# A change to a kernel

A Trainium2 kernel in raw Bass. Each change is traced through the code before it is run; then its result is given, and at the end why.

## The inputs

From the reference program:

~~~python
kernel_name = 'mk_decoder_postln_d1_seqx_r4_3a9f37'
~~~

The reference program's inputs, by name, type and shape:

~~~text
x: float32 [4, 512, 512]
ctx_2048: float32 [4, 512, 512]
L0_attn_Wq: float32 [512, 512]
L0_attn_Wkv_down: float32 [512, 128]
L0_attn_Wk_up: float32 [128, 512]
L0_attn_Wv_up: float32 [128, 512]
L0_xattn_W_qkv: float32 [1536, 512]
L0_xattn_W_o: float32 [512, 512]
L0_xattn_beta_q: float32 []
L0_xattn_beta_k: float32 []
L0_xattn_gate: float32 []
L0_xattn_log_tau: float32 []
L0_ffn_Wg: float32 [8, 512, 512]
L0_ffn_Wu: float32 [8, 512, 512]
L0_ffn_Wd: float32 [8, 512, 512]
L0_ffn_Ga: float32 [2, 512, 64]
L0_ffn_Gb: float32 [2, 64, 512]
L0_ffn_Ua: float32 [2, 512, 64]
L0_ffn_Ub: float32 [2, 64, 512]
L0_ffn_Da: float32 [2, 512, 64]
L0_ffn_Db: float32 [2, 64, 512]
L0_ffn_Wr: float32 [512, 8]
L0_ffn_temperature: float32 [1]
~~~

## The kernel

This version passes the check below. Parts that the changes do not touch are left out, as marked.

~~~python
import math
from contextlib import ExitStack
import numpy as np
import concourse.bass as bass
from concourse import mybir
from concourse.alu_op_type import AluOpType as ALU
ACT = mybir.ActivationFunctionType
AX = mybir.AxisListType.X
F32 = mybir.dt.float32
F16 = mybir.dt.float16
BF16 = mybir.dt.bfloat16
P = 128
B, S, D = 4, 512, 512
H, HD, NOPE = 16, 32, 8
ROPE = HD - NOPE
LAT = 128
E, F, R = 8, 512, 64
NL = 2
TOPK = 54
TT = S // P
DT = D // P
FT = F // P
N = B * S
NT = N // P
EPS = 1e-5
NEG = -1.0e30
SX = 16.0
SW = 64.0
SQ = 4.0
SV = 16.0
SP = 1024.0
SM = 64.0
SNM = 64.0
G = 4
# ... lines 35 to 37 left out
for _t in range(TT):
# ... lines 39 to 47 left out
        A_SEQ += [("pv", _h - 1)]
A_SEQ += [("pv", H - 1)]
# ... lines 50 to 65 stand in the diff
        C_SEQ += [(x, _c, f) for f in range(FT) for x in ("g", "u")]
    if _c:
        C_SEQ += [("d", _c - 1, t) for t in range(TT)]
C_AT = {u: n for n, u in enumerate(C_SEQ)}
# ... lines 70 to 74 left out
class Chain:
    def __init__(self, eng, sem, base=0):
        self.eng, self.sem, self.base, self.n = eng, sem, base, 0
    def link(self, ins, wait=None):
        self.n += 1
        ins.then_inc(self.sem, 1)
        (wait or self.eng.wait_ge)(self.sem, self.base + self.n)
def decoder(nc, a):
    ctx = ExitStack()
    def sem(name):
        return ctx.enter_context(nc.semaphore(name))
    def sb(stack, name, shape, dt=F32):
        return stack.enter_context(nc.sbuf_tensor(name, shape, dt))
    with ctx:
        banks = ctx.enter_context(nc.psum_tensor("banks", [P, 8, 512], F32))
        max_ps = banks[:, 0:3, :].rearrange("p b n -> p (b n)")
        st_ps = banks[:, 3:6, :].rearrange("p b n -> p (b n)")
        resid = sb(ctx, "resid", [P, NT, D])
        identf = sb(ctx, "identf", [P, P])
        ident16 = sb(ctx, "ident16", [P, P], F16)
        identb = sb(ctx, "identb", [P, P], BF16)
        eps = sb(ctx, "eps", [P, 1])
        negc = sb(ctx, "negc", [P, 1])
        stats = sb(ctx, "stats", [P, TT, 6])
        mv = sb(ctx, "mv", [P, TT, 2])
        lnv = sb(ctx, "lnv", [P, TT])
        rstd = sb(ctx, "rstd", [P, TT])
        nwt = sb(ctx, "nwt", [P, TT])
        coef = sb(ctx, "coef", [P, 8])
        wr_raw = sb(ctx, "wr_raw", [P, DT, E])
        wr16 = sb(ctx, "wr16", [P, DT, 2 * E], F16)
# ... lines 106 to 109 left out
        xT = sb(sa, "xT", [P, 2, DT, S], F16)
        cT = sb(sa, "cT", [P, 2, S], F16)
# ... lines 112 to 138 left out
        raw_ku = raw_osb[:, 512:1024]
        raw_vu = raw_osb[:, 1024:1536]
# ... lines 141 to 159 stand in the diff
        tm = sb(ca, "tm", [P, 512])
        ex = sb(ca, "ex", [P, 2, 512])
        attf = sb(ca, "attf", [P, 2, 512])
        attT = sb(ca, "attT", [P, 2, 2, 4, P], F16)
        ca.close()
        w16 = sb(ctx, "w16", [P, 2, 3, 2, 4, 512], F16)
# ... lines 166 to 175 stand in the diff
        w_loaded = sem("w_loaded")
        consts = sem("consts")
# ... lines 178 to 207 left out
        ctx_loaded = sem("ctx_loaded")
        bw_hi = sem("bw_hi")
        bw_lo = sem("bw_lo")
# ... lines 211 to 219 stand in the diff
        b_step = sem("b_step")
        b_var = sem("b_var")
        b_ln = sem("b_ln")
        b_rstd = sem("b_rstd")
        x2_written = sem("x2_written")
        x1_fetched = sem("x1_fetched")
        x2_kept = sem("x2_kept")
        stage_loaded = [sem(f"stage{m}_loaded") for m in range(3)]
        lora_loaded = sem("lora_loaded")
        la_turned = sem("la_turned")
# ... lines 230 to 235 stand in the diff
        wr_step = sem("wr_step")
        logits_ready = sem("logits_ready")
# ... lines 238 to 257 left out
        def wait_a_free(eng, b, u):
            n = A_AT[u]
            eng.wait_ge(a_drained[n % 2], b * A_PER[n % 2] + n // 2)
        def a_bank(u):
# ... lines 262 to 278 stand in the diff
            eng.wait_ge(c_ready, e * C_N + (C_AT[u] + 1))
        def wait_c_free(eng, e, u):
            n = C_AT[u]
            eng.wait_ge(c_drained[n % 8], e * (C_N // 8) + n // 8)
# ... lines 283 to 286 left out
        WN = ["Wg", "Wu", "Wd"]
        block = ctx.enter_context(nc.Block())
        @block.sync
        def _(sp):
# ... lines 291 to 310 left out
            sp.dma_start(raw_o[:, :, :], a["W_o"].rearrange("(t p) n -> p t n", p=P)).then_inc(b_loaded, 16)
            def load_x1(b):
                sp.dma_start(x1row[:, :, :], resid[:, bass.ds(b * TT, TT), :]).then_inc(x1_fetched, 16)
            def load_context(b):
# ... lines 315 to 328 stand in the diff
                    if n:
# ... lines 330 to 339 stand in the diff
                    sp.dma_start(stage[:, m], a[WN[m]][e + 1].rearrange("(t p) n -> p t n", p=P)).then_inc(stage_loaded[m], 16)
            y = a["y"].rearrange("(c t p) d -> c p t d", p=P, t=TT)
            for c in range(B):
                sp.wait_ge(y_ready, c + 1)
                sp.dma_start(y[c], resid[:, c * TT:(c + 1) * TT, :]).then_inc(y_stored, 16)
# ... lines 345 to 350 stand in the diff
            pool.memset(mask_kq[:, :], 0.0).then_inc(consts, 1)
            pool.memset(sel[:, :, :], 0.0).then_inc(consts, 1)
            pool.memset(eps[:, :], EPS).then_inc(consts, 1)
# ... lines 354 to 367 left out
            with pool.Fori(0, B) as b:
                for u in range(2 * TT):
# ... lines 370 to 380 left out
                    nc.gpsimd.tensor_tensor(rows[:, u % 2, :, half:HD], turn_b[:, :, :, 1], turn_b[:, :, :, 0],
                                            ALU.add).then_inc(roped, 1)
                for h in range(H):
# ... lines 384 to 389 stand in the diff
                    c, f = n // FT, n % FT
                    nc.gpsimd.tensor_tensor(mid16[:, c % 2, 1, f, :], midf[:, n % 2, :], mid16[:, c % 2, 0, f, :],
                                            ALU.subtract).then_inc(mid_lo, 1)
        @block.tensor
        def _(pe):
            def three(out, l, r, n, done=None):
                for i in range(n):
                    for j, (x, y) in enumerate(((0, 0), (0, 1), (1, 0))):
                        mm = nc.tensor.matmul(out, l(x, i), r(y, i), start=(i == 0 and j == 0),
                                              stop=(i == n - 1 and j == 2))
                if done is not None:
                    mm.then_inc(done, 1)
                return mm
# ... lines 403 to 504 left out
            for d in range(DT):
                if d:
                    pe.wait_ge(wo_drained, d)
                for t in range(4):
                    mm = nc.tensor.transpose(banks[:, 0, t * P:(t + 1) * P], raw_o[:, t, d * P:(d + 1) * P], identf[:, :])
# ... lines 510 to 578 stand in the diff
                out = banks[:, 7, t * 16:(t + 1) * 16]
                for i in range(DT):
                    for x in range(2):
# ... lines 582 to 604 stand in the diff
                    cs = slice(c * 512, (c + 1) * 512)
                    for f in range(FT):
                        for m, name in enumerate("gu"):
# ... lines 608 to 631 left out
        def _(act):
            def scaled(out, in_, scale):
                return nc.scalar.activation(out, in_, ACT.Copy, scale=scale)
# ... lines 635 to 641 left out
            with act.Fori(0, B) as b:
# ... lines 643 to 674 left out
                def exps(h):
# ... lines 676 to 682 left out
                    nc.scalar.activation(pf[:, h % 2, :], st_ps[:, 0:TRI], ACT.Exp,
                                         scale=1.0 / (SQ * SQ * math.sqrt(HD))).then_inc(exp_done, 1)
# ... lines 685 to 701 left out
                nc.scalar.activation(lnv[:, :], mv[:, :, 1], ACT.Ln, bias=eps[:, 0:1]).then_inc(ln_done, 1)
                act.wait_ge(ln_done, b + 1)
                nc.scalar.activation(rstd[:, :], lnv[:, :], ACT.Exp, scale=-0.5).then_inc(rstd_ready, 1)
# ... lines 705 to 710 stand in the diff
            for d in range(DT):
# ... lines 712 to 769 stand in the diff
            act.wait_ge(r_step, 2)
            nc.scalar.activation(rt[:, 3], rt[:, 2], ACT.Sigmoid).then_inc(r_act, 1)
            act.wait_ge(r_act, 2)
            nc.scalar.activation(rt[:, 4], rt[:, 3], ACT.Abs, bias=negc[:, 0:1]).then_inc(r_act, 1)
# ... lines 774 to 796 stand in the diff
                for c in range(B):
# ... lines 798 to 820 left out
        def _(dve):
            ts_, tt_, stt = nc.vector.tensor_scalar, nc.vector.tensor_tensor, nc.vector.scalar_tensor_tensor
            def low(out, src, hi, scale):
                return stt(out=out, in0=src, scalar=scale, in1=hi, op0=ALU.mult, op1=ALU.subtract)
# ... lines 825 to 833 left out
            def wait_apart(signal, value):
                dve.wait_ge(signal, value)
                dve.sem_inc(passed, 1)
            def refine(chain, n0, n1):
                y, t, v = rstd[:, n0:n1], nwt[:, n0:n1], mv[:, n0:n1, 1]
                chain.link(tt_(t, y, y, ALU.mult))
                chain.link(stt(out=t, in0=v, scalar=EPS, in1=t, op0=ALU.add, op1=ALU.mult))
                chain.link(ts_(t, t, -0.5, 1.5, ALU.mult, ALU.add))
                chain.link(tt_(y, y, t, ALU.mult))
            with dve.Fori(0, B) as b:
                def split(u, out, hi, scale, view=lambda x: x):
                    dve.wait_ge(a_hi, b * len(A_HI) + (A_HI.index(u) + 1))
                    low(out, view(a_bank(u)), hi, scale).then_inc(a_drained[a_slot(u)], 1)
# ... lines 847 to 921 left out
                for t in range(TT):
                    row = resid[:, b * TT + t, :]
# ... lines 924 to 929 left out
            chain.link(ts_(coef[:, 6:7], coef[:, 4:5], -1.0, 1.0, ALU.mult, ALU.add))
            chain.link(tt_(coef[:, 6:7], coef[:, 6:7], coef[:, 2:3], ALU.mult))
            chain.link(stt(out=coef[:, 6:7], in0=coef[:, 4:5], scalar=coef[:, 1:2], in1=coef[:, 6:7], op0=ALU.mult, op1=ALU.add))
# ... lines 933 to 938 stand in the diff
                wqw[:, 0].rearrange("p t n -> p (t n)"), SW).then_inc(bw_lo, 1)
# ... lines 940 to 1022 stand in the diff
            tt3 = rt[:, 2]
            dve_tmp = rt[:, 7]
            tt_(dve_tmp, rt[:, 0], rt[:, 1], ALU.add).then_inc(wr_step, 1)
# ... lines 1026 to 1041 left out
            for pick in range(2):
# ... lines 1043 to 1046 left out
                for sh in (1, 2, 4):
                    chain.link(tt_(dst[:, :, sh:E], src[:, :, sh:E], src[:, :, 0:E - sh], ALU.add))
                    chain.link(nc.vector.tensor_copy(dst[:, :, 0:sh], src[:, :, 0:sh]))
                    src, dst = dst, src
# ... lines 1051 to 1063 left out
            chain.link(tt_(w, w, msk, ALU.add))
            chain.link(nc.vector.tensor_reduce(wsum, w, AX, ALU.add))
            chain.link(ts_(wsum, wsum, 1e-8, None, ALU.max))
# ... lines 1067 to 1092 stand in the diff
                def hidden(c):
                    for f in range(FT):
# ... lines 1095 to 1105 left out
                def add(c):
                    for t in range(TT):
                        u = ("d", c, t)
                        wait_c_filled(dve, e, u)
                        row = resid[:, c * TT + t, :]
                        stt(out=row, in0=c_bank(u), scalar=wt[:, c * TT + t, bass.ds(e, 1)], in1=row,
                            op0=ALU.mult, op1=ALU.add).then_inc(c_drained[C_AT[u] % 8], 1)
                for c in range(B + 1):
                    if c < B:
# ... lines 1115 to 1120 stand in the diff
                    for m in range(3):
                        low_w((pair * 2 + par) + 2, par, m)
            for par in range(2):
                expert(E - 2 + par, par)
            chain = Chain(dve, f_step)
            for c in range(B):
                for t in range(TT):
                    wait_c_drained(dve, E - 1, ("d", c, t))
                    row = resid[:, c * TT + t, :]
# ... lines 1130 to 1137 left out
                for t in range(TT):
                    row = resid[:, c * TT + t, :]
                    ins = ts_(row, row, mv[:, t, 0:1], rstd[:, t:t + 1], ALU.subtract, ALU.mult)
                    if t < TT - 1:
                        chain.link(ins)
# ... lines 1143 to 1153 stand in the diff
    emb = np.arange(S, dtype=np.float32)[:, None] * freqs[None, :].astype(np.float32)
    c, s = np.cos(emb), np.sin(emb)
    both = np.stack([np.stack([c, s], -1), np.stack([s, c], -1)])
# ... lines 1157 to 1180 left out
~~~

## The check

Each version is built for the chip and then run in the instruction-level simulator with its race detector on. The run must end, and the outputs must be finite and agree with the reference within bounds. A version can fail by a data race, a semaphore race, a deadlock, NaN or inf, wrong values, a read of memory that it has not written, or a refusal by the build. The simulator fills memory that was never written with NaN and refuses most reads of bytes that still belong to an earlier tile.

## Change 1, to the kernel above

~~~diff
--- before.py
+++ after.py
@@ -50,16 +50,29 @@
 A_AT = {u: n for n, u in enumerate(A_SEQ)}
 A_N = len(A_SEQ)
 A_PER = [(A_N + 1) // 2, A_N // 2]
-B_SEQ = [("cT", d) for d in range(DT)] + [("A", d) for d in range(DT)] + [("CW", n) for n in range(4)]
-B_SEQ += [("xT", 0), ("xT", 1), ("sc", 0), ("xT", 2), ("sc", 1), ("xT", 3), ("sc", 2), ("sc", 3)]
-for _t in range(TT):
-    B_SEQ += [("aT", _t), ("out", _t)]
-    if _t:
-        B_SEQ += [("x2", _t - 1)]
-B_SEQ += [("x2", TT - 1)]
-B_AT = {u: n for n, u in enumerate(B_SEQ)}
-B_N = len(B_SEQ)
-assert B_N % 8 == 0
+B_BODY = [("aT", 0), ("cT", 0), ("cT", 1), ("out", 0), ("cT", 2), ("cT", 3), ("top", 1), ("norm", 0),
+          ("A", 0), ("A", 1), ("A", 2), ("aT", 1), ("out", 1), ("A", 3), ("xT", 0), ("xT", 1), ("top", 2), ("norm", 1),
+          ("sc", 0), ("aT", 2), ("out", 2), ("top", 3), ("norm", 2), ("xT", 2), ("sc", 1), ("aT", 3), ("out", 3),
+          ("sc", 2), ("xT", 3), ("norm", 3), ("first", 0), ("sc", 3), ("CW", 0), ("CW", 1), ("ln", 0), ("CW", 2), ("CW", 3),
+          ("x2", 0), ("x2", 1), ("x2", 2), ("x2", 3)]
+B_FIRST = [(k, t) for k in ("cT", "A") for t in range(4)]
+B_FIRST += [("xT", 0), ("xT", 1), ("sc", 0), ("xT", 2), ("sc", 1), ("xT", 3), ("sc", 2), ("sc", 3), ("first", 0)]
+B_FIRST += [("CW", t) for t in range(4)]
+B_LAST = [("aT", 0), ("out", 0), ("lr", 0), ("top", 1), ("norm", 0), ("aT", 1), ("out", 1), ("lr", 1), ("top", 2),
+          ("norm", 1), ("aT", 2), ("out", 2), ("lr", 2), ("top", 3), ("norm", 2), ("aT", 3), ("out", 3), ("lr", 3), ("norm", 3),
+          ("lr", 4), ("ln", 0), ("x2", 0), ("x2", 1), ("x2", 2), ("x2", 3), ("lr", 5)]
+B_BANK = {"aT": (0, 1, 0, 1), "out": (2, 3, 2, 3), "x2": (0, 1, 2, 3), "cT": (4, 5, 6, 7), "A": (4, 5, 6, 7),
+          "CW": (4, 5, 6, 7), "xT": (4, 5, 4, 5), "sc": (6, 7, 6, 7)}
+B_NEXT = ("cT", "A", "CW", "xT", "sc")
+def bank_before(seq, n, earlier):
+    at = lambda u: B_BANK[u[0]][u[1]] if u[0] in B_BANK else None
+    for m in range(n - 1, -1, -1):
+        if at(seq[m]) == at(seq[n]):
+            return seq[m], False
+    for u in reversed(earlier):
+        if at(u) == at(seq[n]):
+            return u, True
+    return None, False
 C_SEQ = []
 for _c in range(B + 1):
     if _c < B:
@@ -141,19 +154,23 @@
         sa.close()
         x2T = sb(ctx, "x2T", [P, 2, DT, N], F16)
         stage = sb(ctx, "stage", [P, 3, 4, 512])
+        la_raw = sb(ctx, "la_raw", [P, 4, R])
+        lb_raw = sb(ctx, "lb_raw", [R, 512])
+        laT = sb(ctx, "laT", [R, 2, 512], F16)
+        lb16 = sb(ctx, "lb16", [R, 2, 512], F16)
+        fold = sb(ctx, "fold", [P, 2, 512])
         ca = ctx.enter_context(ExitStack())
         c_raw = sb(ca, "c_raw", [P, 4, D])
         cxT = sb(ca, "cxT", [P, 2, DT, 512], F16)
         wqw = sb(ca, "wqw", [P, 2, 4, D], F16)
         woT = sb(ca, "woT", [P, 2, DT, D], F16)
-        raw_q = sb(ca, "raw_q", [P, 4, D])
-        raw_o = sb(ca, "raw_o", [P, 4, D])
         kq = sb(ca, "kq", [P, 2, DT, 512], F16)
         cw = sb(ca, "cw", [P, 2, 4, D], F16)
         x1row = sb(ca, "x1row", [P, TT, D])
         x2row = sb(ca, "x2row", [P, TT, D])
         x1T = sb(ca, "x1T", [P, 2, 2, DT, P], F16)
         tsc = sb(ca, "tsc", [P, 4, 512])
+        raw_q, raw_o = x2row, tsc
         wk = sb(ca, "wk", [P, 2, 512])
         top8 = sb(ca, "top8", [P, 7, 8])
         small = sb(ca, "small", [P, 2, 4])
@@ -166,10 +183,6 @@
         mid16 = sb(ctx, "mid16", [P, 2, 2, FT, 512], F16)
         sil = sb(ctx, "sil", [P, 2, 512])
         midf = sb(ctx, "midf", [P, 2, 512])
-        la_raw = sb(ctx, "la_raw", [P, 4, R])
-        lb_raw = sb(ctx, "lb_raw", [R, 512])
-        laT = sb(ctx, "laT", [R, 2, 512], F16)
-        lb16 = sb(ctx, "lb16", [R, 2, 512], F16)
         rt = sb(ctx, "rt", [P, 14, NT, E])
         rs1 = sb(ctx, "rs1", [P, 8, NT])
         wt = sb(ctx, "wt", [P, NT, E])
@@ -211,9 +224,9 @@
         wo_ready = sem("wo_ready")
         wo_hi = sem("wo_hi")
         wo_drained = sem("wo_drained")
-        b_ready = sem("b_ready")
-        b_hi = sem("b_hi")
-        b_drained = [sem(f"b_bank{k}_drained") for k in range(8)]
+        b_ready = {k: sem(f"b_{k}_ready") for k in B_BANK}
+        b_hi = {k: sem(f"b_{k}_hi") for k in B_BANK}
+        b_drained = {k: sem(f"b_{k}_drained") for k in B_BANK}
         top_step = sem("top_step")
         ex_ready = sem("ex_ready")
         att_ready = sem("att_ready")
@@ -230,6 +243,7 @@
         lora_hi = sem("lora_hi")
         lora_lo = sem("lora_lo")
         lora_mm = sem("lora_mm")
+        lora_out = sem("lora_out")
         lora_added = sem("lora_added")
         e_hi = sem("e_hi")
         e_lo = sem("e_lo")
@@ -262,17 +276,11 @@
             return banks[:, 6 + a_slot(u), :]
         A_HI = [("xT", d) for d in range(DT)] + [("c",)] + [("v", t) for t in range(TT)]
         def b_bank(u):
-            return banks[:, B_AT[u] % 8, :]
-        def wait_b_filled(eng, b, u):
-            eng.wait_ge(b_ready, b * B_N + (B_AT[u] + 1))
-        def wait_b_drained(eng, b, u):
-            n = B_AT[u]
-            eng.wait_ge(b_drained[n % 8], b * (B_N // 8) + (n // 8 + 1))
-        def wait_b_free(eng, b, u):
-            n = B_AT[u]
-            eng.wait_ge(b_drained[n % 8], b * (B_N // 8) + n // 8)
-        B_SPLIT = [u for u in B_SEQ if u[0] not in ("sc", "out")]
-        B_HI = {u: n for n, u in enumerate(B_SPLIT)}
+            return banks[:, B_BANK[u[0]][u[1]], :]
+        def count(b, u):
+            return b * 4 + (u[1] + 1)
+        def upto(b, u):
+            return b * 4 + (u[1] + 1 + FREE)
         def c_bank(u):
             return banks[:, C_AT[u] % 8, :]
         def wait_c_filled(eng, e, u):
@@ -315,14 +323,13 @@
                 sp.dma_start(c_raw[:, :, :], a["ctx"][b].rearrange("(t p) d -> p t d", p=P)).then_inc(ctx_loaded, 16)
             load_context(0)
             load_x1(0)
-            with sp.Fori(0, B - 1) as b:
-                wait_b_filled(sp, b, ("cT", DT - 1))
-                load_context(b + 1)
-                sp.wait_ge(b_var, b * TT + TT)
-                load_x1(b + 1)
             for m in range(3):
                 sp.dma_start(stage[:, m], a[WN[m]][0].rearrange("(t p) n -> p t n", p=P)).then_inc(stage_loaded[m], 16)
-            sp.wait_ge(x2_kept, 16 * B)
+            with sp.Fori(0, B - 1) as b:
+                sp.wait_ge(b_ready["cT"], upto(b, ("cT", 3)))
+                load_context(b + 1)
+                sp.wait_ge(b_ready["xT"], upto(b, ("xT", 3)))
+                load_x1(b + 1)
             for e in range(NL):
                 for m in range(3):
                     n = 3 * e + m
@@ -330,10 +337,9 @@
                         sp.wait_ge(lora_lo, 2 * n)
                     sp.dma_start(la_raw[:, :, :], a[LORA[m][0]][e].rearrange("(t p) r -> p t r", p=P)).then_inc(lora_loaded, 16)
                     sp.dma_start(lb_raw[:, :], a[LORA[m][1]][e]).then_inc(lora_loaded, 16)
-                if e == 0:
-                    for m in range(3):
-                        sp.wait_ge(e_lo, m + 1)
-                        sp.dma_start(stage[:, m], a[WN[m]][1].rearrange("(t p) n -> p t n", p=P)).then_inc(stage_loaded[m], 16)
+                    if 1 <= n <= 3:
+                        sp.wait_ge(e_lo, n)
+                        sp.dma_start(stage[:, n - 1], a[WN[n - 1]][1].rearrange("(t p) n -> p t n", p=P)).then_inc(stage_loaded[n - 1], 16)
             with sp.Fori(1, E - 1) as e:
                 for m in range(3):
                     sp.wait_ge(e_lo, e * 3 + (m + 1))
@@ -345,6 +351,8 @@
             sp.wait_ge(y_stored, 16 * B)
         @block.gpsimd
         def _(pool):
+            for s in [att_ready, x2_kept] + [d[k] for d in (b_ready, b_drained) for k in B_BANK]:
+                pool.sem_inc(s, FREE)
             for t in (identf, ident16, identb):
                 pool.memset(t[:, :], 0.0).then_inc(consts, 1)
             pool.memset(mask_qk[:, :], 0.0).then_inc(consts, 1)
@@ -384,6 +392,12 @@
                     pool.wait_ge(p_hi, b * H + (h + 1))
                     nc.gpsimd.tensor_tensor(plo[:, h % 2, 0:POOL_COLS], pf[:, h % 2, 0:POOL_COLS],
                                             phi[:, h % 2, 0:POOL_COLS], ALU.subtract).then_inc(p_lo_pool, 1)
+            for n in range(2 * 3 * TT):
+                m, t = n // TT % 3, n % TT
+                if t == 0:
+                    pool.wait_ge(stage_loaded[m], 16 * (n // (3 * TT) + 1))
+                pool.wait_ge(lora_out, n + 1)
+                nc.gpsimd.tensor_tensor(stage[:, m, t, :], stage[:, m, t, :], fold[:, n % 2, :], ALU.add).then_inc(lora_added, 1)
             with pool.Fori(0, E) as e:
                 for n in range(B * FT):
                     pool.wait_ge(mid_hi, e * (B * FT) + (n + 1))
@@ -510,69 +524,74 @@
                 mm.then_inc(wo_ready, 1)
             pe.wait_ge(wo_drained, DT)
             pe.wait_ge(bw_lo, 1)
-            with pe.Fori(0, B) as b:
-                pe.wait_ge(ctx_loaded, b * 16 + 16)
-                for d in range(DT):
-                    u = ("cT", d)
-                    wait_b_free(pe, b, u)
-                    for t in range(4):
-                        mm = nc.tensor.transpose(b_bank(u)[:, t * P:(t + 1) * P], c_raw[:, t, d * P:(d + 1) * P], identf[:, :])
-                    mm.then_inc(b_ready, 1)
-                for d in range(DT):
-                    wait_b_drained(pe, b, ("cT", d))
-                for d in range(DT):
-                    wait_b_free(pe, b, ("A", d))
-                    three(b_bank(("A", d)), lambda x, i: wqw[:, x, i, d * P:(d + 1) * P], lambda y, i: cxT[:, y, i, :], 4, b_ready)
+            def low_rank(n):
+                pe.wait_ge(lora_loaded, 32 * (n + 1))
+                if n:
+                    pe.wait_ge(lora_lo, 2 * n)
                 for t in range(4):
-                    wait_b_free(pe, b, ("CW", t))
-                    three(b_bank(("CW", t)), lambda x, i: cxT[:, x, i, t * P:(t + 1) * P], lambda y, i: woT[:, y, i, :], 4, b_ready)
-                def turn_x(t, name, src):
-                    u = (name, t)
-                    wait_b_free(pe, b, u)
-                    for d in range(DT):
-                        mm = nc.tensor.transpose(b_bank(u)[:, d * P:(d + 1) * P], src(d), identf[:, :])
-                    mm.then_inc(b_ready, 1)
-                def scores(t):
-                    u = ("sc", t)
-                    wait_b_drained(pe, b, ("xT", t))
-                    if t == 0:
-                        for d in range(DT):
-                            wait_b_drained(pe, b, ("A", d))
-                    wait_b_free(pe, b, u)
-                    three(b_bank(u), lambda x, i: x1T[:, t % 2, x, i, :], lambda y, i: kq[:, y, i, :], DT, b_ready)
-                def weighted(t):
-                    pe.wait_ge(att_ready, b * TT + (t + 1))
-                    turn_x(t, "aT", lambda n: attf[:, t % 2, n * P:(n + 1) * P])
-                    wait_b_drained(pe, b, ("aT", t))
-                    if t == 0:
-                        for n in range(4):
-                            wait_b_drained(pe, b, ("CW", n))
-                    u = ("out", t)
-                    wait_b_free(pe, b, u)
-                    three(b_bank(u), lambda x, i: attT[:, t % 2, x, i, :], lambda y, i: cw[:, y, i, :], 4, b_ready)
-                def turn_x2(t):
-                    pe.wait_ge(x2_written, b * TT + (t + 1))
-                    turn_x(t, "x2", lambda d: x2row[:, t, d * P:(d + 1) * P])
-                def turn_x1(t):
-                    turn_x(t, "xT", lambda d: x1row[:, t, d * P:(d + 1) * P])
-                pe.wait_ge(x1_fetched, b * 16 + 16)
-                turn_x1(0)
-                turn_x1(1)
-                scores(0)
-                turn_x1(2)
-                scores(1)
-                turn_x1(3)
-                scores(2)
-                scores(3)
-                for t in range(TT):
-                    weighted(t)
-                    if t:
-                        turn_x2(t - 1)
-                turn_x2(TT - 1)
-            for t in range(TT):
-                wait_b_drained(pe, B - 1, ("x2", t))
-            for t in range(8):
-                pe.wait_ge(b_drained[t], B * (B_N // 8))
+                    mm = nc.tensor.transpose(banks[0:R, 4, t * P:(t + 1) * P], la_raw[:, t, :], identf[:, :])
+                mm.then_inc(la_turned, 1)
+                pe.wait_ge(lora_lo, 2 * (n + 1))
+                for t in range(4):
+                    ts = slice(t * P, (t + 1) * P)
+                    if 4 * n + t >= 3:
+                        pe.wait_ge(lora_out, 4 * n + t - 2)
+                    three(banks[:, 5 + (4 * n + t) % 3, :], lambda x, i: laT[:, x, ts], lambda y, i: lb16[:, y, :], 1, lora_mm)
+            def cross(seq, b, nxt, earlier):
+                for n, (k, t) in enumerate(seq):
+                    u = (k, t)
+                    own = nxt if k in B_NEXT else b
+                    if k in B_BANK:
+                        v, before = bank_before(seq, n, earlier)
+                        if v is not None:
+                            of = nxt if v[0] in B_NEXT else b
+                            pe.wait_ge(b_drained[v[0]], upto(of - 1 if before else of, v))
+                        bank = b_bank(u)
+                    if k == "cT":
+                        if t == 0:
+                            pe.wait_ge(ctx_loaded, own * 16 + 16)
+                        for i in range(4):
+                            mm = nc.tensor.transpose(bank[:, i * P:(i + 1) * P], c_raw[:, i, t * P:(t + 1) * P], identf[:, :])
+                        mm.then_inc(b_ready[k], 1)
+                    elif k == "A":
+                        if t == 0:
+                            pe.wait_ge(b_drained["cT"], upto(own, ("cT", 3)))
+                        three(bank, lambda x, i: wqw[:, x, i, t * P:(t + 1) * P], lambda y, i: cxT[:, y, i, :], 4, b_ready[k])
+                    elif k == "CW":
+                        three(bank, lambda x, i: cxT[:, x, i, t * P:(t + 1) * P], lambda y, i: woT[:, y, i, :], 4, b_ready[k])
+                    elif k in ("xT", "aT", "x2"):
+                        if k == "xT" and t == 0:
+                            pe.wait_ge(x1_fetched, own * 16 + 16)
+                        if k == "aT":
+                            pe.wait_ge(att_ready, upto(own, u))
+                        if k == "x2":
+                            pe.wait_ge(x2_written, count(own, u))
+                        src = {"xT": x1row[:, t, :], "aT": attf[:, t % 2, :], "x2": x2row[:, t, :]}[k]
+                        for i in range(4):
+                            mm = nc.tensor.transpose(bank[:, i * P:(i + 1) * P], src[:, i * P:(i + 1) * P], identf[:, :])
+                        mm.then_inc(b_ready[k], 1)
+                    elif k == "sc":
+                        pe.wait_ge(b_drained["xT"], upto(own, ("xT", t)))
+                        if t == 0:
+                            pe.wait_ge(b_drained["A"], upto(own, ("A", 3)))
+                        three(bank, lambda x, i: x1T[:, t % 2, x, i, :], lambda y, i: kq[:, y, i, :], DT, b_ready[k])
+                    elif k == "out":
+                        pe.wait_ge(b_drained["aT"], upto(own, ("aT", t)))
+                        if t == 0:
+                            pe.wait_ge(b_drained["CW"], upto(own, ("CW", 3)))
+                        three(bank, lambda x, i: attT[:, t % 2, x, i, :], lambda y, i: cw[:, y, i, :], 4, b_ready[k])
+                    elif k == "lr":
+                        low_rank(t)
+            cross(B_FIRST, None, 0, [])
+            for k in ("A", "CW", "xT", "sc"):
+                pe.wait_ge(b_drained[k], upto(0, (k, 3)))
+            with pe.Fori(0, B - 1) as b:
+                cross(B_BODY, b, b + 1, B_BODY)
+            for k in ("CW", "sc"):
+                pe.wait_ge(b_drained[k], upto(B - 1, (k, 3)))
+            cross(B_LAST, B - 1, B, B_BODY)
+            for k in ("aT", "out", "x2"):
+                pe.wait_ge(b_drained[k], upto(B - 1, (k, 3)))
             pe.wait_ge(wr_step, 2)
             for t in range(NT):
                 ts = slice(t * P, (t + 1) * P)
@@ -582,23 +601,7 @@
                         mm = nc.tensor.matmul(out, x2T[:, x, i, ts], wr16[:, i, :], start=(i == 0 and x == 0),
                                               stop=(i == DT - 1 and x == 1))
             mm.then_inc(logits_ready, 1)
-            def low_rank(e, m):
-                n = 3 * e + m
-                pe.wait_ge(lora_loaded, 32 * (n + 1))
-                if n:
-                    pe.wait_ge(lora_added, 4 * n)
-                for t in range(4):
-                    mm = nc.tensor.transpose(banks[0:R, 0, t * P:(t + 1) * P], la_raw[:, t, :], identf[:, :])
-                mm.then_inc(la_turned, 1)
-                pe.wait_ge(lora_lo, 2 * (n + 1))
-                for t in range(4):
-                    ts = slice(t * P, (t + 1) * P)
-                    three(banks[:, 1 + t, :], lambda x, i: laT[:, x, ts], lambda y, i: lb16[:, y, :], 1, lora_mm)
-            for m in range(3):
-                low_rank(0, m)
-            for m in range(3):
-                low_rank(1, m)
-            pe.wait_ge(lora_added, 24)
+            pe.wait_ge(lora_out, 24)
             pe.wait_ge(r_act, 1)
             def expert(e, par):
                 def ffn_in(c):
@@ -705,6 +708,7 @@
             act.wait_ge(s_loaded, 96)
             nc.scalar.activation(coef[:, 4:5], coef[:, 0:1], ACT.Exp, scale=-1.0).then_inc(coef_act, 1)
             nc.scalar.activation(coef[:, 5:6], coef[:, 3:4], ACT.Exp).then_inc(coef_act, 1)
+            scaled(wr16[:, :, 0:E], wr_raw[:, :, :], SW).then_inc(wr_step, 1)
             act.wait_ge(x1_written, NT)
             act.wait_ge(b_loaded, 32)
             scaled(wqw[:, 0], raw_q[:, :, :], SW).then_inc(bw_hi, 1)
@@ -712,58 +716,63 @@
                 act.wait_ge(wo_ready, d + 1)
                 scaled(woT[:, 0, d, :], banks[:, 0, :], SW).then_inc(wo_hi, 1)
             act.wait_ge(coef_step, COEF_STEPS)
-            with act.Fori(0, B) as b:
-                def high(u, dst, scale):
-                    wait_b_filled(act, b, u)
-                    scaled(dst, b_bank(u).rearrange("p (t n) -> p t n", n=dst.shape[-1]) if len(dst.shape) == 3 else b_bank(u),
-                           scale).then_inc(b_hi, 1)
-                act.wait_ge(att_ready, b * TT)
-                for d in range(DT):
-                    high(("cT", d), cxT[:, 0, d, :], SX)
-                for d in range(DT):
-                    high(("A", d), kq[:, 0, d, :], 1.0 / SW)
+            def low_rank(n):
+                act.wait_ge(la_turned, n + 1)
+                if n:
+                    act.wait_ge(lora_mm, 4 * n)
+                scaled(laT[:, 0, :], banks[0:R, 4, :], SW).then_inc(lora_hi, 1)
+                scaled(lb16[:, 0, :], lb_raw[:, :], SW).then_inc(lora_hi, 1)
                 for t in range(4):
-                    high(("CW", t), cw[:, 0, t, :], 1.0 / SW)
-                def high_x1(t):
-                    high(("xT", t), x1T[:, t % 2, 0], SX)
-                def evac_scores(t):
-                    u = ("sc", t)
-                    wait_b_filled(act, b, u)
-                    nc.scalar.activation(tsc[:, t, :], b_bank(u), ACT.Copy, scale=coef[:, 7:8]).then_inc(b_drained[B_AT[u] % 8], 1)
-                def exps_of(t):
-                    act.wait_ge(top_step, b * (TT * TOP_STEPS) + (t * TOP_STEPS + 2))
-                    if t >= 2:
-                        act.wait_ge(att_ready, b * TT + (t - 1))
-                    nc.scalar.activation(ex[:, t % 2, :], tsc[:, t, :], ACT.Exp, bias=small[:, t % 2, 0:1]).then_inc(ex_ready, 1)
-                def ln_tile(t):
-                    act.wait_ge(b_var, b * TT + (t + 1))
-                    nc.scalar.activation(lnv[:, t:t + 1], mv[:, t, 1:2], ACT.Ln, bias=eps[:, 0:1]).then_inc(b_ln, 1)
-                    act.wait_ge(b_ln, b * TT + (t + 1))
-                    nc.scalar.activation(rstd[:, t:t + 1], lnv[:, t:t + 1], ACT.Exp, scale=-0.5).then_inc(b_rstd, 1)
-                def high_x2(t):
-                    cols = bass.ds(b * S + t * P, P)
-                    high(("x2", t), x2T[:, 0, :, cols], SX)
-                high_x1(0)
-                high_x1(1)
-                evac_scores(0)
-                high_x1(2)
-                evac_scores(1)
-                high_x1(3)
-                evac_scores(2)
-                evac_scores(3)
-                exps_of(0)
-                for t in range(TT):
-                    high(("aT", t), attT[:, t % 2, 0], SP)
-                    if t + 1 < TT:
-                        exps_of(t + 1)
-                    ln_tile(t)
-                    if t:
-                        high_x2(t - 1)
-                high_x2(TT - 1)
-                act.dma_start(resid[:, bass.ds(b * TT, TT), :], x2row[:, :, :]).then_inc(x2_kept, 16)
+                    i = 4 * n + t
+                    act.wait_ge(lora_mm, i + 1)
+                    if i >= 2:
+                        act.wait_ge(lora_added, i - 1)
+                    scaled(fold[:, i % 2, :], banks[:, 5 + i % 3, :], 1.0 / (SW * SW)).then_inc(lora_out, 1)
+                if n < 3:
+                    act.wait_ge(lora_added, 4 * (n + 1))
+                    scaled(w16[:, 0, n, 0], stage[:, n], SW).then_inc(e_hi, 1)
+            def cross(seq, b, nxt):
+                for k, t in seq:
+                    u = (k, t)
+                    own = nxt if k in B_NEXT else b
+                    if k in ("cT", "A", "CW", "xT", "aT", "x2"):
+                        act.wait_ge(b_ready[k], upto(own, u))
+                        if k == "CW" and t == 0:
+                            act.wait_ge(b_ready["out"], upto(own - 1, ("out", 3)))
+                        if k == "aT":
+                            act.wait_ge(b_ready["out"], upto(own, u) - 2)
+                        dst = {"cT": lambda: cxT[:, 0, t, :], "A": lambda: kq[:, 0, t, :], "CW": lambda: cw[:, 0, t, :],
+                               "xT": lambda: x1T[:, t % 2, 0], "aT": lambda: attT[:, t % 2, 0],
+                               "x2": lambda: x2T[:, 0, :, bass.ds(own * S + t * P, P)]}[k]()
+                        src = b_bank(u) if len(dst.shape) == 2 else b_bank(u).rearrange("p (t n) -> p t n", n=P)
+                        scale = {"cT": SX, "A": 1.0 / SW, "CW": 1.0 / SW, "xT": SX, "aT": SP, "x2": SX}[k]
+                        scaled(dst, src, scale).then_inc(b_hi[k], 1)
+                        if u == ("x2", 3):
+                            act.dma_start(resid[:, bass.ds(own * TT, TT), :], x2row[:, :, :]).then_inc(x2_kept, 16)
+                    elif k == "sc":
+                        act.wait_ge(b_ready[k], upto(own, u))
+                        act.wait_ge(att_ready, upto(own - 1, u))
+                        nc.scalar.activation(tsc[:, t, :], b_bank(u), ACT.Copy, scale=coef[:, 7:8]).then_inc(b_drained[k], 1)
+                    elif k in ("top", "first"):
+                        g = (b if k == "top" else nxt) * TT + t
+                        act.wait_ge(top_step, g * TOP_STEPS + 2)
+                        act.wait_ge(att_ready, g - 1 + FREE)
+                        nc.scalar.activation(ex[:, t % 2, :], tsc[:, t, :], ACT.Exp, bias=small[:, t % 2, 0:1]).then_inc(ex_ready, 1)
+                    elif k == "ln":
+                        act.wait_ge(b_var, b * TT + TT)
+                        nc.scalar.activation(lnv[:, :], mv[:, :, 1], ACT.Ln, bias=eps[:, 0:1]).then_inc(b_ln, 1)
+                        act.wait_ge(b_ln, b + 1)
+                        nc.scalar.activation(rstd[:, :], lnv[:, :], ACT.Exp, scale=-0.5).then_inc(b_rstd, 1)
+                    elif k == "lr":
+                        low_rank(t)
+            act.wait_ge(bw_lo, 1)
+            act.wait_ge(wo_drained, DT)
+            cross(B_FIRST, None, 0)
+            with act.Fori(0, B - 1) as b:
+                cross(B_BODY, b, b + 1)
+            act.wait_ge(b_drained["CW"], upto(B - 1, ("CW", 3)))
+            cross(B_LAST, B - 1, B)
             act.wait_ge(x2_written, NT)
-            act.wait_ge(x2_kept, 16 * B)
-            scaled(wr16[:, :, 0:E], wr_raw[:, :, :], SW).then_inc(wr_step, 1)
             act.wait_ge(logits_ready, 1)
             scaled(rt[:, 0:2].rearrange("p a t e -> p t a e"), banks[:, 7, 0:NT * 16].rearrange("p (t a e) -> p t a e", t=NT, a=2),
                    1.0 / (SX * SW)).then_inc(r_act, 1)
@@ -774,23 +783,8 @@
             act.wait_ge(r_act, 3)
             nc.scalar.activation(rt[:, 5], rt[:, 4], ACT.Exp, scale=-1.0 / 0.1).then_inc(r_act, 1)
             nc.scalar.activation(rt[:, 6], rt[:, 4], ACT.Exp, scale=-1.0 / 0.3).then_inc(r_act, 1)
-            def low_rank(e, m):
-                n = 3 * e + m
-                act.wait_ge(la_turned, n + 1)
-                if n:
-                    act.wait_ge(lora_mm, 4 * n)
-                scaled(laT[:, 0, :], banks[0:R, 0, :], SW).then_inc(lora_hi, 1)
-                scaled(lb16[:, 0, :], lb_raw[:, :], SW).then_inc(lora_hi, 1)
             for m in range(3):
-                low_rank(0, m)
-            for m in range(3):
-                act.wait_ge(stage_loaded[m], 16)
-                act.wait_ge(lora_added, 4 * (m + 1))
-                scaled(w16[:, 0, m, 0], stage[:, m], SW).then_inc(e_hi, 1)
-            for m in range(3):
-                low_rank(1, m)
-            for m in range(3):
-                act.wait_ge(stage_loaded[m], 32)
+                act.wait_ge(b_ready["out"], upto(B - 1, ("out", 3)))
                 act.wait_ge(lora_added, 4 * (m + 4))
                 scaled(w16[:, 1, m, 0], stage[:, m], SW).then_inc(e_hi, 1)
             def expert(e, par):
@@ -933,6 +927,8 @@
             chain.link(ts_(coef[:, 6:7], coef[:, 6:7], D ** -0.5, 1.0 / (SX * SX), ALU.mult, ALU.mult))
             chain.link(tt_(coef[:, 7:8], coef[:, 6:7], coef[:, 5:6], ALU.mult))
             assert chain.n == COEF_STEPS
+            dve.wait_ge(wr_step, 1)
+            low(wr16[:, :, E:2 * E], wr_raw[:, :, :], wr16[:, :, 0:E], SW).then_inc(wr_step, 1)
             dve.wait_ge(x1_written, NT)
             dve.wait_ge(bw_hi, 1)
             low(wqw[:, 1].rearrange("p t n -> p (t n)"), raw_q[:, :, :].rearrange("p t n -> p (t n)"),
@@ -940,83 +936,78 @@
             for d in range(DT):
                 dve.wait_ge(wo_hi, d + 1)
                 low(woT[:, 1, d, :], banks[:, 0, :], woT[:, 0, d, :], SW).then_inc(wo_drained, 1)
-            with dve.Fori(0, B) as b:
-                def split(u, out, hi, scale):
-                    dve.wait_ge(b_hi, b * len(B_SPLIT) + (B_HI[u] + 1))
-                    bank = b_bank(u)
-                    if len(out.shape) == 3:
-                        bank = bank.rearrange("p (t n) -> p t n", n=out.shape[-1])
-                    low(out, bank, hi, scale).then_inc(b_drained[B_AT[u] % 8], 1)
-                for d in range(DT):
-                    split(("cT", d), cxT[:, 1, d, :], cxT[:, 0, d, :], SX)
-                for d in range(DT):
-                    split(("A", d), kq[:, 1, d, :], kq[:, 0, d, :], 1.0 / SW)
-                for t in range(4):
-                    split(("CW", t), cw[:, 1, t, :], cw[:, 0, t, :], 1.0 / SW)
-                for t in range(TT):
-                    split(("xT", t), x1T[:, t % 2, 1], x1T[:, t % 2, 0], SX)
-                top = Chain(dve, top_step, b * (TT * TOP_STEPS))
-                chain = Chain(dve, b_step, b * (TT * B_STEPS))
-                def top_k(t):
-                    wait_b_drained(dve, b, ("sc", t))
-                    wait_apart(att_ready, b * TT + t)
-                    sm = small[:, t % 2]
-                    src = tsc[:, t, :]
-                    top.link(nc.vector.max(top8[:, 0, :], src))
-                    top.link(ts_(sm[:, 0:1], top8[:, 0, 0:1], -1.0, None, ALU.mult))
-                    top.link(ts_(tm[:, :], src, sm[:, 0:1], None, ALU.add), wait_apart)
-                    for r in range((TOPK - 1) // 8):
-                        top.link(nc.vector.match_replace(wk[:, r % 2, :], top8[:, r, :], src, -3.0e38), wait_apart)
-                        src = wk[:, r % 2, :]
-                        top.link(nc.vector.max(top8[:, r + 1, :], src), wait_apart)
-                    last = (TOPK - 1) % 8
-                    top.link(ts_(sm[:, 1:2], top8[:, (TOPK - 1) // 8, last:last + 1], sm[:, 0:1], None, ALU.add))
-                    dve.wait_ge(ex_ready, b * TT + (t + 1))
-                    if t >= 2:
-                        wait_b_filled(dve, b, ("aT", t - 2))
-                    stt(out=attf[:, t % 2, :], in0=tm[:, :], scalar=sm[:, 1:2], in1=ex[:, t % 2, :], op0=ALU.is_ge,
-                        op1=ALU.mult, accum_out=sm[:, 2:3]).then_inc(att_ready, 1)
-                def turned(t):
-                    split(("aT", t), attT[:, t % 2, 1], attT[:, t % 2, 0], SP)
-                def norm(t):
-                    sm = small[:, t % 2]
-                    dve.wait_ge(att_ready, b * TT + (t + 1))
-                    chain.link(nc.vector.reciprocal(sm[:, 3:4], sm[:, 2:3]))
-                    chain.link(ts_(sm[:, 3:4], sm[:, 3:4], 1.0 / (SP * SX), None, ALU.mult))
-                    u = ("out", t)
-                    wait_b_filled(dve, b, u)
-                    if t == 0:
-                        dve.wait_ge(x2_kept, b * 16)
-                    row = x2row[:, t, :]
-                    stt(out=row, in0=b_bank(u), scalar=sm[:, 3:4], in1=x1row[:, t, :], op0=ALU.mult, op1=ALU.add)\
-                        .then_inc(b_drained[B_AT[u] % 8], 1)
-                    n = B_AT[u]
-                    wait_apart(b_drained[n % 8], b * (B_N // 8) + (n // 8 + 1))
-                    chain.link(nc.vector.bn_stats(stats[:, t, :], row), wait_apart)
-                    nc.vector.bn_aggr(mv[:, t, :], stats[:, t, :]).then_inc(b_var, 1)
-                def finish(t):
-                    row = x2row[:, t, :]
-                    dve.wait_ge(b_rstd, b * TT + (t + 1))
-                    refine(chain, t, t + 1)
-                    ts_(row, row, mv[:, t, 0:1], rstd[:, t:t + 1], ALU.subtract, ALU.mult).then_inc(x2_written, 1)
-                def low_x2(t):
-                    cols = bass.ds(b * S + t * P, P)
-                    split(("x2", t), x2T[:, 1, :, cols], x2T[:, 0, :, cols], SX)
-                top_k(0)
-                for t in range(TT):
-                    turned(t)
-                    if t + 1 < TT:
-                        top_k(t + 1)
-                    norm(t)
-                    finish(t)
-                    if t:
-                        low_x2(t - 1)
-                low_x2(TT - 1)
-                assert top.n == TT * TOP_STEPS, top.n
-                assert chain.n == TT * B_STEPS, chain.n
-            dve.wait_ge(x2_kept, 16 * B)
-            dve.wait_ge(wr_step, 1)
-            low(wr16[:, :, E:2 * E], wr_raw[:, :, :], wr16[:, :, 0:E], SW).then_inc(wr_step, 1)
+            def low_w(e, par, m):
+                dve.wait_ge(e_hi, e * 3 + (m + 1))
+                low(w16[:, par, m, 1].rearrange("p t n -> p (t n)"), stage[:, m].rearrange("p t n -> p (t n)"),
+                    w16[:, par, m, 0].rearrange("p t n -> p (t n)"), SW).then_inc(e_lo, 1)
+            def low_rank(n):
+                for k, (dst, src) in enumerate(((laT, banks[0:R, 4, :]), (lb16, lb_raw[:, :]))):
+                    dve.wait_ge(lora_hi, 2 * n + k + 1)
+                    low(dst[:, 1, :], src, dst[:, 0, :], SW).then_inc(lora_lo, 1)
+            def top_k(t, b, top):
+                g = b * TT + t
+                dve.wait_ge(b_drained["sc"], upto(b, ("sc", t)))
+                wait_apart(att_ready, g + FREE)
+                sm = small[:, t % 2]
+                src = tsc[:, t, :]
+                top.link(nc.vector.max(top8[:, 0, :], src))
+                top.link(ts_(sm[:, 0:1], top8[:, 0, 0:1], -1.0, None, ALU.mult))
+                top.link(ts_(tm[:, :], src, sm[:, 0:1], None, ALU.add), wait_apart)
+                for r in range((TOPK - 1) // 8):
+                    top.link(nc.vector.match_replace(wk[:, r % 2, :], top8[:, r, :], src, -3.0e38), wait_apart)
+                    src = wk[:, r % 2, :]
+                    top.link(nc.vector.max(top8[:, r + 1, :], src), wait_apart)
+                last = (TOPK - 1) % 8
+                top.link(ts_(sm[:, 1:2], top8[:, (TOPK - 1) // 8, last:last + 1], sm[:, 0:1], None, ALU.add))
+                dve.wait_ge(ex_ready, g + 1)
+                dve.wait_ge(b_ready["aT"], g - 1 + FREE)
+                stt(out=attf[:, t % 2, :], in0=tm[:, :], scalar=sm[:, 1:2], in1=ex[:, t % 2, :], op0=ALU.is_ge,
+                    op1=ALU.mult, accum_out=sm[:, 2:3]).then_inc(att_ready, 1)
+            def cross(seq, b, nxt):
+                chain = None if b is None else Chain(dve, b_step, b * B_STEPS)
+                for k, t in seq:
+                    u = (k, t)
+                    own = nxt if k in B_NEXT else b
+                    if k in ("cT", "A", "CW", "xT", "aT", "x2"):
+                        dve.wait_ge(b_hi[k], count(own, u))
+                        dst = {"cT": lambda h: cxT[:, h, t, :], "A": lambda h: kq[:, h, t, :], "CW": lambda h: cw[:, h, t, :],
+                               "xT": lambda h: x1T[:, t % 2, h], "aT": lambda h: attT[:, t % 2, h],
+                               "x2": lambda h: x2T[:, h, :, bass.ds(own * S + t * P, P)]}[k]
+                        src = b_bank(u) if len(dst(0).shape) == 2 else b_bank(u).rearrange("p (t n) -> p t n", n=P)
+                        scale = {"cT": SX, "A": 1.0 / SW, "CW": 1.0 / SW, "xT": SX, "aT": SP, "x2": SX}[k]
+                        low(dst(1), src, dst(0), scale).then_inc(b_drained[k], 1)
+                    elif k in ("top", "first"):
+                        of = b if k == "top" else nxt
+                        top_k(t, of, Chain(dve, top_step, (of * TT + t) * TOP_STEPS))
+                    elif k == "norm":
+                        sm = small[:, t % 2]
+                        dve.wait_ge(att_ready, upto(b, u))
+                        chain.link(nc.vector.reciprocal(sm[:, 3:4], sm[:, 2:3]))
+                        chain.link(ts_(sm[:, 3:4], sm[:, 3:4], 1.0 / (SP * SX), None, ALU.mult))
+                        dve.wait_ge(b_ready["out"], upto(b, ("out", t)))
+                        if t == 0:
+                            dve.wait_ge(x2_kept, b * 16 + FREE)
+                        row = x2row[:, t, :]
+                        stt(out=row, in0=b_bank(("out", t)), scalar=sm[:, 3:4], in1=resid[:, b * TT + t, :], op0=ALU.mult,
+                            op1=ALU.add).then_inc(b_drained["out"], 1)
+                        wait_apart(b_drained["out"], upto(b, ("out", t)))
+                        chain.link(nc.vector.bn_stats(stats[:, t, :], row), wait_apart)
+                        nc.vector.bn_aggr(mv[:, t, :], stats[:, t, :]).then_inc(b_var, 1)
+                    elif k == "ln":
+                        dve.wait_ge(b_rstd, b + 1)
+                        refine(chain, 0, TT)
+                        for i in range(TT):
+                            row = x2row[:, i, :]
+                            ts_(row, row, mv[:, i, 0:1], rstd[:, i:i + 1], ALU.subtract, ALU.mult).then_inc(x2_written, 1)
+                    elif k == "lr":
+                        low_rank(t)
+                        if 1 <= t <= 3:
+                            low_w(0, 0, t - 1)
+                assert chain is None or chain.n == B_STEPS, chain.n
+            cross(B_FIRST, None, 0)
+            with dve.Fori(0, B - 1) as b:
+                cross(B_BODY, b, b + 1)
+            cross(B_LAST, B - 1, B)
             chain = Chain(dve, r_step)
             chain.link(nc.vector.reciprocal(temp[:, 1:2], temp[:, 0:1]))
             dve.wait_ge(r_act, 1)
@@ -1067,26 +1058,6 @@
             chain.link(nc.vector.reciprocal(wsum, wsum))
             chain.link(ts_(wsum, wsum, 1.0 / (SM * SW), None, ALU.mult))
             chain.link(tt_(wt[:, :, :], w, over(wsum), ALU.mult))
-            def low_rank(e, m):
-                n = 3 * e + m
-                for k, (dst, src) in enumerate(((laT, banks[0:R, 0, :]), (lb16, lb_raw[:, :]))):
-                    dve.wait_ge(lora_hi, 2 * n + k + 1)
-                    low(dst[:, 1, :], src, dst[:, 0, :], SW).then_inc(lora_lo, 1)
-                dve.wait_ge(stage_loaded[m], 16 * (e + 1))
-                for t in range(4):
-                    dve.wait_ge(lora_mm, 4 * n + t + 1)
-                    stt(out=stage[:, m, t, :], in0=banks[:, 1 + t, :], scalar=1.0 / (SW * SW), in1=stage[:, m, t, :],
-                        op0=ALU.mult, op1=ALU.add).then_inc(lora_added, 1)
-            def low_w(e, par, m):
-                dve.wait_ge(e_hi, e * 3 + (m + 1))
-                low(w16[:, par, m, 1].rearrange("p t n -> p (t n)"), stage[:, m].rearrange("p t n -> p (t n)"),
-                    w16[:, par, m, 0].rearrange("p t n -> p (t n)"), SW).then_inc(e_lo, 1)
-            for m in range(3):
-                low_rank(0, m)
-            for m in range(3):
-                low_w(0, 0, m)
-            for m in range(3):
-                low_rank(1, m)
             for m in range(3):
                 low_w(1, 1, m)
             def expert(e, par):
@@ -1115,6 +1086,7 @@
                         hidden(c)
                     if c:
                         add(c - 1)
+            dve.wait_ge(x2_kept, 16 * B + FREE)
             with dve.Fori(0, E // 2 - 1) as pair:
                 for par in range(2):
                     expert(pair * 2 + par, par)
@@ -1143,11 +1115,12 @@
                     else:
                         ins.then_inc(y_ready, 1)
                         dve.wait_ge(y_ready, c + 1)
+FREE = 16
 AHEAD = 5
 POOL_COLS = 896
 A_NORM = 1 + 4 * TT - 1 + 4
 TOP_STEPS = 3 + 2 * ((TOPK - 1) // 8) + 1
-B_STEPS = 3 + 4
+B_STEPS = 3 * TT + 4
 COEF_STEPS = 7
 def rotary_tables():
     freqs = np.float32(1.0) / np.float32(10000.0) ** (np.arange(0, ROPE, 2, dtype=np.float32) / np.float32(ROPE))
~~~

### Trace

1. Hunks in order.
 - Sequences: `B_SEQ` becomes `B_FIRST`, `B_BODY` and `B_LAST`, with the `B_BANK` map and `bank_before`.
 - Buffers: `la_raw`, `lb_raw`, `laT`, `lb16` and new `fold` sit before `ca`; `raw_q, raw_o = x2row, tsc`.
 - Semaphores: `b_ready`, `b_hi` and `b_drained` per kind; new `lora_out`; helpers `count` and `upto`.
 - SP: stage loads move before the b loop, the `x2_kept` wait goes, expert 1 stage loads interleave with LoRA loads.
 - Pool: `sem_inc(s, FREE)`; LoRA adds into `stage`.
 - PE: `cross`; `low_rank(n)` on banks 4 to 7, before the logits in bank 7.
 - ACT: `cross`, `fold` evacuation, early `wr16` and `w16`.
 - DVE: `cross`; norm reads `resid`; one `ln` per b; `x2_kept` wait moved before the experts.
 - Constants: `FREE = 16`, `B_STEPS = 3 * TT + 4`.

2. Overlay after `ca.close()`. Offsets per partition in ca: c_raw 0, cxT 8192, wqw 16384, woT 24576, kq 32768, cw 40960, x1row 49152, x2row 57344, x1T 65536, tsc 69632, wk 77824. `w16` takes 49152 bytes: par 0 covers c_raw, cxT and wqw; par 1 covers woT, kq and cw. Could ACT write par 0 in `lr` 0 while PE still reads cxT? ACT first executes `act.wait_ge(b_drained["CW"], upto(B - 1, ("CW", 3)))`, which follows every cT, A and CW matmul. Par 1 waits for `b_ready["out"]` at 3*4+4+16 = 32. Both are ordered.

3. `mid16` covers 49152 to 65536, so x1row and x2row. ACT lost its x2_kept wait. DVE has `dve.wait_ge(x2_kept, 16 * B + FREE)` before any expert, and Pool's subtraction takes both `midf` and the high half. The writer of the high half is left out. `rt`, `rs1` and `wt` end at 81920, inside tsc and wk, whose last users precede the routing.

4. The aliases. raw_q is read by ACT and DVE before any norm writes x2row. raw_o is read by PE transposes, and ACT passes `act.wait_ge(wo_drained, DT)` before writing tsc. The SP loads before line 311 are left out.

5. Offset semaphores. Pool adds 16 before its memsets of the identities. `upto(0, ("cT", 0))` = 17. PE raises cT at most 16 times in all, so 17 needs Pool's 16 plus PE's first. For b=0, aT 0 in bank 0 finds x2 0 in the earlier body: upto(-1) = -4+1+16 = 13, met by 16. `att_ready` at g=0 is 15 for ACT and 16 for DVE, before the first DVE increment. No count is ambiguous here.

6. Bank turns in `B_BODY`: cT 0 (bank 4) follows CW 0 of the earlier body, `of - 1` = b, so 17 at b=0, which is CW 0 of `B_FIRST`. At b=2 it is 25. x2 0 follows aT 2, x2 2 follows out 2. In `B_LAST`, aT 0 follows x2 0 with of-1 = 2: 8+1+16 = 25. These match the drains.

7. Buffer reuse in the pipeline. x1T slot 0 is rewritten at xT 2 after sc 0 in PE's order, and matmuls complete in program order per the Trainium skill's TensorE page. tsc is guarded by `upto(own - 1, u)` on att_ready. attT is guarded by `upto(own, u) - 2` on `b_ready["out"]`. cw is guarded by out 3 of own-1. `small` slot 0 is read by norm 2 before `("first", 0)` refills it.

8. Chain counts. top_k links 3 + 12 + 1 = 16 = TOP_STEPS. Norm links 3 each, times 4, plus refine's 4 gives 16 = B_STEPS, so the assert holds. Would `resid` in norm race with the x2 DMA? That DMA follows `b_ready["x2"]`, which follows x2_written after all norms of b. SP's next x1 load touches other rows.

9. LoRA against deadlock. SP at n=1 loads la and lb, then waits e_lo 1. DVE supplies that in lr 1 after low_rank(1), needing e_hi 1 from ACT lr 0, needing lora_added 4 from Pool. At n=2 and n=3 the same pattern gives e_lo 2 and 3. Second stage loads for m=0..2 precede Pool's n=12, 16 and 20 by their `stage_loaded` waits. No cycle appears.

10. LoRA buffers inside the sequence. fold slot i%2 waits `lora_added` i-1. Bank 5+i%3 waits `lora_out` i-2, so i=3 waits 1 for i=0. Entry into banks 4 to 7 follows the CW and sc drains. la_raw reload waits lora_lo 2n. These hold as long as PE stays in `low_rank`.

11. Now the exit from `B_LAST`. Its last element is `("lr", 5)`, so i = 20, 21, 22, 23. Banks are 5+20%3 = 7, then 5, 6, and 5+23%3 = 7. Before i=23 PE waits `lora_out` 21, which only frees i=20. It then writes all 512 columns of bank 7 and increments `lora_mm` to 24. ACT reads that bank on all partitions with `scaled(fold[:, i % 2, :], banks[:, 5 + i % 3, :], ...)` after `lora_mm` 24.

12. What does PE do next? It waits `b_drained` aT, out and x2 at 32, `wr_step` 2, and then writes `out = banks[:, 7, t * 16:(t + 1) * 16]` with start on the first matmul. Do those waits imply ACT's read of i=23? The x2 drain comes from DVE at x2 3, before lr 5 in its sequence. wr_step 2 comes from before the wqw work. All are met before i=23 was even issued. The line `pe.wait_ge(lora_out, 24)` stands after `mm.then_inc(logits_ready, 1)`, too late for the logits.

13. Could a left-out line close it? The loop head `for t in range(NT)` and `ts = slice(...)` end one hunk, the `out` line is printed next, and the matmul follows. No hidden wait fits between. PE's own in-order completion orders its two writes, not ACT's read. The logits for t=0 write columns 0:16, which ACT still has to read for i=23. ACT may also be waiting for Pool's `lora_added` 22 before this read, widening the window. The Trainium skill's PSUM page states that a TensorE write and a ScalarE read in one bank and quadrant at once are a collision, unarbitrated. The Trainium skill also says engines are ordered only by semaphores.

14. In the old code the logits came before any low_rank, and low_rank used banks 0 to 4, so this overlap is new. The remaining places: the experts' PE entry waits for `lora_out` 24 and `r_act` 1, so the last LoRA banks and the logits are evacuated by then.

15. Weighing. Slots, counts, overlays and pipeline order close. The unguarded one is bank 7 between LoRA step 23 and the router logits, with no ordering on any schedule, so the detector should report it at that point. If it were not reported, wrong fold values in expert 1's Wd would follow. The forecast is a data race.

Verdict before the run: it fails with a data race (chance of passing: 4 in 100).

### Result

The version failed with a data race.

~~~text
PsumBankConflict: PSUM bank conflict (core 0): Activation READ(banks) and the earlier PE WRITE(banks) both use PSUM bank 7, partitions 0-31, and nothing orders them: the earlier instruction is PE instruction #4716 and engine Activation is only synchronized with PE instructions through #4672.
Prior Instruction I-2659 :  PE Matmult out=[dt.float32@banks_set+3664:[[4096, 128], [1, 16]]] in=[dt.float16@wr16_set+16:[[64, 128], [1, 16]], dt.float16@x2T_set+10880:[[16384, 128], [1, 128]]] start_tensor_calc=False stop_tensor_calc=False tile_size=(128, 128) tile_position=(0, 0) 
Current Instruction I-4823 : ACT Activation wait:S[lora_added]>=22 out=[dt.float32@fold_set+512:[[1024, 128], [1, 512]]] in=[dt.float32@banks_set+3584:[[4096, 128], [1, 512]], 0, 0.000244140625, 0] func=ActivationFunctionType.Copy  update:S[lora_out]++1
~~~

## Trying a fix

Steps 11 to 13 found this fault: PE instruction #4716 is a router logits matmul in bank 7, and Activation, synchronized only through #4672, is reading that bank into `fold` after `lora_added` 22. The logits need `lora_out` 24 first, so that wait moves ahead of them.

~~~diff
--- before.py
+++ after.py
@@ -593,4 +593,5 @@
             for k in ("aT", "out", "x2"):
                 pe.wait_ge(b_drained[k], upto(B - 1, (k, 3)))
+            pe.wait_ge(lora_out, 24)
             pe.wait_ge(wr_step, 2)
             for t in range(NT):
@@ -602,5 +603,4 @@
                                               stop=(i == DT - 1 and x == 1))
             mm.then_inc(logits_ready, 1)
-            pe.wait_ge(lora_out, 24)
             pe.wait_ge(r_act, 1)
             def expert(e, par):
~~~

Count 24 comes only after ACT has read all 24 LoRA banks, so every logits write follows them. No cycle arises: those reads need `lora_mm` and Pool's additions, which need SP's stage loads and `e_lo` up to 3, none of which needs the logits. The experts still follow the wait in PE's order. The remaining risk is a hidden fault in the experts, where the overlay over `x1row`, `x2row` and `tsc` is first used and some lines are left out. Chance of passing: 85 in 100.

The patched version passed the check.

The pass confirms that the early wait closes the reported conflict; the patched version was not run on a chip. It cures the fault, since the wait now precedes the first logits write, and gives up only the logits' overlap with ACT's last evacuations. "24 LoRA banks" is wrong: 24 products pass through three banks. `tsc` is not first overlaid in the experts: `rt`, which the logits evacuation writes, already covers half of it.

## Why change 1 failed

The rule that decides is the PSUM rule of step 13: two engines that use one bank and quadrant must be ordered, whatever the columns. Before the change the logits also used bank 7, but they came before every LoRA step and after waits on all eight `b_drained`, and `low_rank` stayed in banks 0 to 4. On a chip, logits could overwrite LoRA products that ACT had not yet read, and overlapping accesses would raise a collision with wrong data.

The trace in hindsight. The trace's forecast was right. Steps 11 to 13 decided it, and they hold: the bank arithmetic, the waits that are met without ACT's last read, and the late `lora_out` wait. Step 12 asked the right question of each wait instead of trusting their number. Step 3 left the writer of the `mid16` high half open, and step 4 the SP loads before the printed ones; both rest on left-out lines. The patched version passes with only that wait moved, so under this check the overlays, the offset counts and the bank turns of steps 2 to 10 raise no fault. Step 15's wrong values in expert 1's Wd were not observed in any run.

To carry over. When work is moved ahead of an old user of the same PSUM bank, take the moved work's last evacuation of that bank and look for a wait on it, or on something ordered after it, before the old user's first write. A wait that stands after that write, or that can be met before that evacuation, does not order the two.
